# A change to a kernel

A Trainium2 kernel in raw Bass for eight cores. Each change is traced through the code before it is run; then its result is given, and at the end why.

## The inputs

From the reference program:

~~~python
kernel_name = 'mk_xattn_seq_d2_seqx_r8_3f70e7'
~~~

The reference program's inputs, by name, type and shape, before any split over the cores:

~~~text
x: float32 [32, 64, 256]
ctx_1024: float32 [32, 64, 128]
pos_1xS: int32 [1, 64]
mask_BxS_ik0: int32 [32, 64]
L0_xattn_W_mem: float32 [256, 128]
L0_xattn_W_gate: float32 [256, 512]
L0_xattn_b_gate: float32 [256]
L0_xattn_norm_w: float32 [256]
L1_xattn_ln_in_w: float32 [256]
L1_xattn_ln_post_attn_w: float32 [256]
L1_xattn_ln_post_cross_w: float32 [256]
L1_xattn_v_qkv: float32 [256, 768]
L1_xattn_l_qkv: float32 [256, 768]
L1_xattn_v_dense: float32 [256, 256]
L1_xattn_l_dense: float32 [256, 256]
L1_xattn_cq_w: float32 [256, 128]
L1_xattn_ckv_w: float32 [128, 256]
L1_xattn_cdense_w: float32 [128, 256]
L1_xattn_v_gate: float32 [256, 688]
L1_xattn_v_up: float32 [256, 688]
L1_xattn_v_down: float32 [688, 256]
L1_xattn_l_gate: float32 [256, 688]
L1_xattn_l_up: float32 [256, 688]
L1_xattn_l_down: float32 [688, 256]
~~~

## The kernel

This version passes the check below. Parts that the changes do not touch are left out, as marked.

~~~python
from contextlib import ExitStack
import concourse.bass as bass
from concourse import mybir
F32 = mybir.dt.float32
F32R = mybir.dt.float32r
I32 = mybir.dt.int32
ALU = mybir.AluOpType
ACT = mybir.ActivationFunctionType
AX_X = mybir.AxisListType.X
P = 128
B, S, D, C = 32, 64, 256, 128
CORES = 8
TOK = B * S // CORES
NT = TOK // P
KD = D // P
E = 2
HEADS = 16
HD, CHD = D // HEADS, C // HEADS
PAIRS = HEADS // 2
INNER = 688
FULL = INNER // P
LEFT = INNER - FULL * P
UP_LEFT = 64
UNITS = FULL + 1
EPS = 1e-6
MASKED = -1e30
VB, CVB = 2 * HD + 2, 2 * CHD + 2
GU = FULL * 2 * P + UP_LEFT + LEFT
QKV = 3 * D
STAGE = 8 * P
RING = 5
EPS_COL = D
AT_LN = P + S + 8
AT_TRIG = AT_LN + 3 * KD
AT_POS = AT_TRIG + 2 * HD
AT_MASK = AT_POS + S
FIXED = AT_MASK + 2 * NT
def build_program(nc, a, out):
    with ExitStack() as ctx:
        def sb(name, shape, dt=F32):
            return ctx.enter_context(nc.sbuf_tensor(name, shape, dt))
        def sem(name):
            return ctx.enter_context(nc.semaphore(name))
        def sems(name, n):
            return [sem(f"{name}{k}") for k in range(n)]
        qkv_hi, qkv_lo = sb("qkv_hi", [P, KD, E, QKV], F32R), sb("qkv_lo", [P, KD, E, QKV], F32R)
        gu_hi, gu_lo = sb("gu_hi", [P, KD * E * GU], F32R), sb("gu_lo", [P, KD * E * GU], F32R)
# ... lines 48 to 52 left out
        with (nc.sbuf_tensor("xw", [P, KD * C + KD * TOK], F32) as xw,
              nc.sbuf_tensor("cx", [P, TOK + 2 * C], F32) as cx,
              nc.sbuf_tensor("w_l0", [P, KD * D + 2 * D], F32) as w_l0,
              nc.sbuf_tensor("q0", [P, TOK], F32) as q0,
              nc.sbuf_tensor("p0", [P, 2, P], F32) as p0,
              nc.sbuf_tensor("am", [P, TOK], F32) as am,
              nc.sbuf_tensor("xn", [P, NT * D + D], F32) as xn):
            pass
        HB = 3
        hb = sb("hb", [P, HB, TOK])
        h_hi, h_lo = sb("h_hi", [P, UNITS, TOK], F32R), sb("h_lo", [P, UNITS, TOK], F32R)
        up_left = sb("up_left", [LEFT, TOK])
        t_hi, t_lo = sb("t_hi", [P, KD, E, TOK], F32R), sb("t_lo", [P, KD, E, TOK], F32R)
        f = sb("f", [P, NT, D + 1])
        res = sb("res", [P, NT, D + 1])
        sm = sb("sm", [P, NT, 2, 512])
        v_tok = sb("v_tok", [P, NT, D])
        q_t = sb("q_t", [P, NT, 2, P])
# ... lines 71 to 84 left out
        ident, causal, consts = fixed[:, 0:P], fixed[:, P:P + S], fixed[:, P + S:P + S + 8]
# ... lines 86 to 102 left out
        ps = ctx.enter_context(nc.psum_tensor("ps", [P, 8, 512], F32))
# ... lines 104 to 111 left out
        w_cdense, ln_mlp = w_late[:, at_cdense:at_cdense + D], w_late[:, at_cdense + D:]
        def SC(t, c):
            return 4 * t + c
        def G(t):
            return 4 * t + 2
        def H(t):
            return 4 * t + 3
        def unit_bank(n):
            return SC(n // 2 % NT, n % 2)
        SC0, P0T, GM, TRIG, Q0 = SC(0, 0), SC(0, 1), SC(1, 0), SC(1, 1), H(1)
        CK, CV = SC(0, 0), SC(0, 1)
        def tile(t):
            return slice(t * P, (t + 1) * P)
        def inner(n):
            return slice(0, P if n < FULL else LEFT)
        def gu_part(w, n, k=0, e=0, u=0):
            width = 2 * P if n < FULL else UP_LEFT + LEFT
            at = n * KD * E * 2 * P + (k * E + e) * width + u * P
            return w[:, at:at + min(P, width)]
        chunks = [(a["w_qkv"][k, e], P, QKV, qkv_hi[:, k, e], qkv_lo[:, k, e]) for k in range(KD) for e in range(E)]
        DENSE_CHUNK = len(chunks)
        chunks += [(a["w_dense"], P, KD * E * D, dense_hi[:, :, :].rearrange("p k n -> p (k n)"),
                    dense_lo[:, :, :].rearrange("p k n -> p (k n)"))]
        GU_CHUNK = len(chunks)
        for n in range(UNITS):
            cols = slice(n * KD * E * 2 * P, min((n + 1) * KD * E * 2 * P, KD * E * GU))
            chunks.append((a["w_gu"][:, cols], P, cols.stop - cols.start, gu_hi[:, cols], gu_lo[:, cols]))
        DOWN_CHUNK = len(chunks)
        dh, dl = (w[:, 0:FULL].rearrange("p n c -> p (n c)") for w in (down_hi, down_lo))
        for n in range(0, FULL, 2):
            cols = slice(n * E * D, min(n + 2, FULL) * E * D)
            chunks.append((a["w_down"][:, cols], P, cols.stop - cols.start, dh[:, cols], dl[:, cols]))
        chunks.append((a["w_down_left"], LEFT, E * D, down_hi[0:LEFT, FULL], down_lo[0:LEFT, FULL]))
        def turn(n):
            return n // RING + 1
        def down_chunk(n):
            return DOWN_CHUNK + (n // 2 if n < FULL else (FULL + 1) // 2)
        xw_in, cx_in, gxf_in, gate_m_in, b_in, xn_in, late_in = (
            sem(n) for n in "xw_in cx_in gxf_in gate_m_in b_in xn_in late_in".split())
        stored = sem("stored")
        raw_in, w_hi_r, w_lo_r = (sems(n, RING) for n in "raw_in w_hi_r w_lo_r".split())
        zeroed, filled, scale_r, cq_w_r = sem("zeroed"), sem("filled"), sem("scale_r"), sem("cq_w_r")
# ... lines 154 to 170 left out
        ctxt_mm, ctx_hi_r, ctx_lo_r, dense_mm, x2_v, x2_r = (
            sem(n) for n in "ctxt_mm ctx_hi_r ctx_lo_r dense_mm x2_v x2_r".split())
        x2t_mm, x2t_r, cq_mm, cq_r = sem("x2t_mm"), sem("x2t_r"), sem("cq_mm"), sem("cq_r")
        cctxt_mm, cctxt_r, cd_mm, x3_r = sem("cctxt_mm"), sem("cctxt_r"), sem("cd_mm"), sem("x3_r")
        mi_r, mi_hi_r, mi_lo_r, mit_hi_mm, mit_lo_mm, mit_hi_r, mit_lo_r = (
            sem(n) for n in "mi_r mi_hi_r mi_lo_r mit_hi_mm mit_lo_mm mit_hi_r mit_lo_r".split())
        gu_mm, th_r, tg_r, h_r, h_hi_r, h_lo_r, down_mm, y_v, y_r = (
            sem(n) for n in "gu_mm th_r tg_r h_r h_hi_r h_lo_r down_mm y_v y_r".split())
        def f32(ap):
            return ap.bitcast(F32)
        block = ctx.enter_context(nc.Block())
        @block.sync
        def _(sp):
            def load_chunk(n):
                src, rows, cols = chunks[n][:3]
                if n >= RING:
                    sp.wait_ge(w_lo_r[n % RING], turn(n - RING))
                sp.dma_start(stage[0:rows, n % RING, 0:cols], src).then_inc(raw_in[n % RING], 16)
            sp.dma_start(xw[:, :], a["xw"]).then_inc(xw_in, 16)
            sp.dma_start(cx[:, :], a["cx"]).then_inc(cx_in, 16)
            sp.dma_start(gxf[:, :], a["gxf"]).then_inc(gxf_in, 16)
            sp.dma_start(w_l0[:, 0:KD * D + D], a["w_gate_m"]).then_inc(gate_m_in, 16)
            sp.dma_start(b_row[:, :], a["b_gate"]).then_inc(b_in, 16)
            load_chunk(0)
            load_chunk(1)
            sp.dma_start(xn[:, :], a["xn"]).then_inc(xn_in, 16)
            load_chunk(2)
            load_chunk(3)
            sp.dma_start(w_late[:, :], a["w_late"]).then_inc(late_in, 16)
            for n in range(4, len(chunks)):
                load_chunk(n)
            for t in range(NT):
                sp.wait_ge(y_r, t + 1)
                sp.dma_start(out[t], y[:, t, :]).then_inc(stored, 16)
            sp.wait_ge(stored, 16 * NT)
        @block.scalar
        def _(act):
            def copy(out_, in_, scale=1.0):
                return act.activation(out_, in_, ACT.Copy, scale=scale)
            def split_chunk(n):
                _, rows, cols, hi, _ = chunks[n]
                act.wait_ge(raw_in[n % RING], 16 * turn(n))
                copy(hi, stage[0:rows, n % RING, 0:cols]).then_inc(w_hi_r[n % RING], 1)
            def squares(n, t):
                return (sm[:, t, 0, :], sm[:, t, 1, :], kblk[:, t].rearrange("p m e n -> p (m e n)"),
                        vblk[:, t].rearrange("p b h c -> p (b h c)"))[n]
            def mean_square(n, t, x, width):
                act.activation(squares(n, t)[:, 0:width], x[:, t, 0:width],
                               ACT.Square, scale=float(D) ** -0.5,
                               accum_out=mean_sq[:, n, t:t + 1]).then_inc(sq_r[n], 1)
            def ck_blocks():
                act.wait_ge(ck_mm, 1)
                for m in range(4):
                    last = copy(ckblk[:, m, :], ps[:, CK, 0:TOK], consts[:, 2 + m:3 + m])
                last.then_inc(ck_r, 1)
            def q0_out():
                act.wait_ge(q0_mm, 1)
                copy(q0[:, :], ps[:, Q0, 0:TOK], float(D) ** -0.5).then_inc(q0_r, 1)
            def exp0():
                act.wait_ge(low0_r, 1)
                act.activation(p0[:, 0, :], p0[:, 0, :], ACT.Exp).then_inc(exp0_r, 1)
            def gm_out():
                act.wait_ge(gm_mm, 1)
                copy(w_ctx[:, D:2 * D], ps[:, GM, 0:D]).then_inc(gm_r, 1)
            def p0_t_out():
                act.wait_ge(p0t_mm, 1)
                copy(p0[:, 1, :], ps[:, P0T, 0:P]).then_inc(p0t_r, 1)
            def am_out(t):
                act.wait_ge(am_mm, t + 1)
                copy(am[:, tile(t)], ps[:, H(t), 0:P]).then_inc(am_r, 1)
            def trig_out():
                act.wait_ge(trig_mm, 1)
                copy(trig[:, :, :], ps[:, TRIG, 0:2 * HD]).then_inc(trig_r, 1)
            def mask_tables():
                act.wait_ge(gxf_in, 16)
                copy(ident_r[:, :], ident)
                copy(causal_r[:, :], causal).then_inc(mask_set, 1)
            def diagonals(t):
                act.wait_ge(picks, 1)
                for e in range(E):
                    last = copy(diag[:, t, e, :], ident, pick[:, e, t:t + 1])
                last.then_inc(diag_r, 1)
            def gate(t):
                act.wait_ge(mcz_mm, t + 1)
                act.activation(f[:, t, 0:D], ps[:, G(t), D:2 * D], ACT.Tanh, scale=0.5).then_inc(tanh_r, 1)
            def squares_f(t):
                act.wait_ge(fused, t + 1)
                mean_square(0, t, f, D + 1)
            def squares_g(t):
                act.wait_ge(g_r, t + 1)
                mean_square(1, t, res, D)
            def split_ft(t):
                act.wait_ge(ft_mm, t + 1)
                act.wait_ge(scale_r, 1)
                for k in range(KD):
                    copy(t_hi[:, k, :, tile(t)], ps[:, H(t), k * E * P:(k + 1) * E * P].rearrange("p (e n) -> p e n", e=E),
                         qkv_scale[:, k:k + 1]).then_inc(ft_hi, 1)
            def trig_scale(t):
                act.wait_ge(rms_r[1], t + 1)
                if t == 0:
                    act.wait_ge(trig_r, 1)
                copy(trig_s[:, t], trig[:, :, :], rms[:, 1, t:t + 1]).then_inc(trigs_r, 1)
            def residual(t):
                act.wait_ge(rms_r[0], t + 1)
                copy(res[:, t, 0:D], res[:, t, 0:D], rms[:, 0, t:t + 1]).then_inc(x1_r, 1)
            def values_out(t):
                act.wait_ge(v_mm, t + 1)
                act.wait_ge(rms_r[1], t + 1)
                copy(v_tok[:, t, :], ps[:, H(t), 0:D], rms[:, 1, t:t + 1]).then_inc(v_r, 1)
            def fill_vblk(t):
                act.wait_ge(v_r, t + 1)
                v = v_tok[:, t, :].rearrange("p (h e c) -> p h e c", h=PAIRS, e=2)
                for b in range(2):
                    for e in range(2):
                        last = copy(vblk[64 * e:64 * e + 64, t, b, :, e * HD:(e + 1) * HD], v[64 * b:64 * b + 64, :, e, :])
                last.then_inc(vb_r, 1)
            def q_out(t):
                act.wait_ge(qt_mm, t + 1)
                copy(q_t[:, t, :, :], ps[:, G(t), 0:2 * P]).then_inc(qt_r, 1)
            def probs(t, k, c):
                act.wait_ge(low_r[k], 2 * t + c + 1)
                if k == 1:
                    act.wait_ge(rms_r[2], t + 1)
                x = sm[:, t, c, :]
                act.activation(x, x, ACT.Exp, scale=float(HD) ** -0.5 if k == 0 else rms[:, 2, t:t + 1]
                               ).then_inc(exp_r[k], 1)
            def probs_t_out(t, k, c):
                act.wait_ge(pt_mm[k], 2 * t + c + 1)
                copy(sm[:, t, c, :], ps[:, SC(t, c), :]).then_inc(pt_r[k], 1)
            def ctx_t_out(t):
                act.wait_ge(ctxt_mm, t + 1)
                copy(ctx_hi[:, t], ps[:, G(t), 0:D].rearrange("p (k n) -> p k n", k=KD)).then_inc(ctx_hi_r, 1)
            def squares_x2(t):
                act.wait_ge(x2_r, t + 1)
                mean_square(2, t, res, D + 1)
            def x2_t_out(t):
                act.wait_ge(x2t_mm, t + 1)
                copy(x2_t[:, t], ps[:, G(t), 0:D]).then_inc(x2t_r, 1)
            def cq_out(t):
                act.wait_ge(cq_mm, t + 1)
                copy(cq_t[:, t, :], ps[:, G(t), 2 * P:3 * P], float(CHD) ** -0.5).then_inc(cq_r, 1)
            def cctx_t_out(t):
                act.wait_ge(cctxt_mm, t + 1)
                copy(cctx_t[:, t, :], ps[:, G(t), 3 * P:4 * P]).then_inc(cctxt_r, 1)
            def squares_x3(t):
                act.wait_ge(cd_mm, t + 1)
                act.activation(squares(3, t)[:, 0:D + 1], ps[:, H(t), 0:D + 1], ACT.Square, scale=float(D) ** -0.5,
                               accum_out=mean_sq[:, 3, t:t + 1]).then_inc(sq_r[3], 1)
            def mi_high(t):
                act.wait_ge(mi_r, t + 1)
                act.wait_ge(rms_r[3], t + 1)
                copy(mi_hi[:, t, :], f[:, t, 0:D], rms[:, 3, t:t + 1]).then_inc(mi_hi_r, 1)
            def mi_high_out(t):
                act.wait_ge(mit_hi_mm, t + 1)
                copy(t_hi[:, :, :, tile(t)], ps[:, G(t), :].rearrange("p (k e n) -> p k e n", k=KD, e=E)
                     ).then_inc(mit_hi_r, 1)
            def tanh_unit(n):
                act.wait_ge(gu_mm, n + 1)
                if n >= HB:
                    act.wait_ge(h_lo_r, n + 1 - HB)
                r = inner(n)
                if n == FULL:
                    copy(up_left[:, :], ps[UP_LEFT:UP_LEFT + LEFT, unit_bank(n), 0:TOK])
                act.activation(hb[r, n % HB, :], ps[r, unit_bank(n), 0:TOK], ACT.Tanh, scale=0.5).then_inc(th_r, 1)
            def split_h(n):
                act.wait_ge(h_r, n + 1)
                r = inner(n)
                copy(h_hi[r, n, :], hb[r, n % HB, :]).then_inc(h_hi_r, 1)
            act.preload_act_table(ACT.Exp)
            q0_out()
            exp0()
            diagonals(0)
            diagonals(1)
            gm_out()
# ... lines 345 to 402 left out
            cctx_t_out(1)
            squares_x3(1)
            mi_high(1)
            mi_high_out(1)
            split_chunk(8)
            split_chunk(9)
            tanh_unit(0)
            split_chunk(10)
            tanh_unit(1)
            split_chunk(11)
            split_h(0)
            tanh_unit(2)
            split_chunk(12)
            split_h(1)
            tanh_unit(3)
            split_chunk(13)
            split_h(2)
            tanh_unit(4)
            split_chunk(14)
            split_h(3)
            tanh_unit(5)
            split_h(4)
            split_h(5)
        @block.vector
        def _(dve):
            def split_hi(n):
                _, rows, cols, hi, _ = chunks[n]
                dve.wait_ge(raw_in[n % RING], 16 * turn(n))
                dve.tensor_copy(hi, stage[0:rows, n % RING, 0:cols]).then_inc(w_hi_r[n % RING], 1)
            def split_lo(n):
                _, rows, cols, hi, lo = chunks[n]
                dve.wait_ge(w_hi_r[n % RING], turn(n))
                dve.tensor_tensor(lo, stage[0:rows, n % RING, 0:cols], f32(hi), ALU.subtract).then_inc(w_lo_r[n % RING], 1)
            def lo_part(out_, full, hi_part):
                return dve.tensor_tensor(out_, full, f32(hi_part), ALU.subtract)
            def weighted_sum(out_, in0, factor, in1):
                return dve.scalar_tensor_tensor(out=out_, in0=in0, scalar=factor, in1=in1, op0=ALU.mult, op1=ALU.add)
            def idle_zeros():
                dve.memset(f32(idle[:, :]), 0.0).then_inc(idle_set, 1)
            def fixed_columns():
                for x in (f, res):
                    dve.memset(x[:, :, EPS_COL:EPS_COL + 1], (EPS * D) ** 0.5)
                dve.memset(ones_row[:, :], 1.0).then_inc(zeroed, 1)
            def ones_in_blocks():
                dve.wait_ge(zeroed, 2)
                for e in range(2):
                    dve.memset(vblk[64 * e:64 * e + 64, :, :, :, 2 * HD + e:2 * HD + e + 1], 1.0)
                    last = dve.memset(cvblk[64 * e:64 * e + 64, :, :, :, 2 * CHD + e:2 * CHD + e + 1], 1.0)
                last.then_inc(filled, 1)
            def softmax0_and_picks():
# ... lines 453 to 457 left out
                dve.tensor_tensor(p, sc0, top0[:, :].unsqueeze(2).to_broadcast([P, NT, S]),
                                  ALU.subtract).then_inc(low0_r, 1)
                dve.wait_ge(gxf_in, 16)
                dve.tensor_scalar(mask_is1[:, :, :], mask_in, 1.0, None, ALU.is_equal).then_inc(is1, 1)
                dve.wait_ge(is1, 1)
                dve.scalar_tensor_tensor(out=pick[:, 0, :], in0=mask_is1[:, 0, :], scalar=consts[:, 6:7],
                                         in1=mask_is1[:, 1, :], op0=ALU.mult, op1=ALU.mult).then_inc(pick_v, 1)
                dve.wait_ge(exp0_r, 1)
                dve.tensor_reduce(sum0[:, 0, :], p, AX_X, ALU.add).then_inc(sum0_r, 1)
                dve.wait_ge(pick_v, 1)
                dve.tensor_scalar(pick[:, 1, :], pick[:, 0, :], -1.0, 1.0, ALU.mult, ALU.add).then_inc(picks, 1)
                dve.wait_ge(sum0_r, 1)
                dve.reciprocal(sum0[:, 1, :], sum0[:, 0, :]).then_inc(inv0_r, 1)
                dve.wait_ge(picks, 1)
                dve.tensor_scalar(pick_half[:, :, :], pick[:, :, :], 0.5, None, ALU.mult).then_inc(half_r, 1)
                dve.wait_ge(inv0_r, 1)
                dve.tensor_tensor(p, p, sum0[:, 1, :].unsqueeze(2).to_broadcast([P, NT, S]), ALU.mult).then_inc(p0_r, 1)
            def positions():
                dve.wait_ge(gxf_in, 16)
                dve.tensor_copy(pos_f[:, :], pos_i).then_inc(pos_done, 1)
                dve.wait_ge(pos_done, 1)
                dve.tensor_scalar(pos_neg[:, :], pos_f[:, :], 0.0, float(S), ALU.is_lt, ALU.mult).then_inc(pos_done, 1)
                dve.wait_ge(pos_done, 2)
                dve.tensor_tensor(pos_f[:, :], pos_f[:, :], pos_neg[:, :], ALU.add).then_inc(pos_done, 1)
                dve.wait_ge(pos_done, 3)
                dve.tensor_scalar(pos_f[:, :], pos_f[:, :], 0.0, float(S - 1), ALU.max, ALU.min).then_inc(pos_done, 1)
                dve.wait_ge(pos_done, 4)
                dve.tensor_scalar(onehot[:, :, :], pos_f[:, :].unsqueeze(1).to_broadcast([S, 2, S]),
                                  consts[0:S, 7:8], None, ALU.is_equal).then_inc(pos_done, 1)
            def fuse(t):
                x = f[:, t, 0:D]
                dve.wait_ge(tanh_r, t + 1)
                dve.scalar_tensor_tensor(out=x, in0=x, scalar=1.0, in1=ps[:, G(t), 0:D],
                                         op0=ALU.add, op1=ALU.mult).then_inc(gated, 1)
                dve.wait_ge(gated, t + 1)
                dve.wait_ge(xn_in, 16)
                weighted_sum(x, x, 0.5, x_tok[:, t, :]).then_inc(fused, 1)
            def weigh(t):
                dve.wait_ge(fused, t + 1)
                dve.wait_ge(xn_in, 16)
                dve.tensor_tensor(res[:, t, 0:D], f[:, t, 0:D], norm0, ALU.mult).then_inc(g_r, 1)
# ... lines 499 to 505 left out
            def rotary(t, part):
# ... lines 507 to 517 left out
                last.then_inc(rope_parts, 1)
                dve.wait_ge(rope_parts, 2 * t + (1 if part else 2))
                dve.tensor_tensor(ra, ra, rb, ALU.add).then_inc(k_rope if part else q_rope, 1)
            def k_out(t):
                dve.wait_ge(kt_mm, t + 1)
                k = ps[:, H(t), D:2 * D].rearrange("p (m n) -> p m n", m=2)
                dve.tensor_tensor(kblk[:, t], k.unsqueeze(2).to_broadcast([P, 2, 2, P]),
                                  consts[:, 0:2].unsqueeze(1).unsqueeze(3).to_broadcast([P, 2, 2, P]), ALU.mult).then_inc(kb_r, 1)
            def less_top(t, k, c):
                src = ps[:, SC(t, c), :].rearrange("p (g s) -> p g s", s=S)
# ... lines 528 to 532 left out
                dve.tensor_tensor(to, src, highest.unsqueeze(2).to_broadcast([P, 8, S]),
                                  ALU.subtract).then_inc(low_r[k], 1)
            def context(t, k):
                width, block_, to = ((HD, VB, ctx_n), (CHD, CVB, cctx_n))[k]
                dve.wait_ge(pv_mm[k], t + 1)
                pv = ps[:, H(t), 0:PAIRS * block_].rearrange("p (h c) -> p h c", c=block_)
                dve.reciprocal(inv[:, t, :, :], pv[:, :, 2 * width:block_]).then_inc(inv_r[k], 1)
                dve.wait_ge(inv_r[k], t + 1)
                to = to[:, t, :].rearrange("p (h e c) -> p h e c", h=PAIRS, e=2)
# ... lines 542 to 553 left out
            def ctx_t_low(t):
                dve.wait_ge(ctx_hi_r, t + 1)
                lo_part(ctx_lo[:, t], ps[:, G(t), 0:D].rearrange("p (k n) -> p k n", k=KD), ctx_hi[:, t]).then_inc(ctx_lo_r, 1)
            def add_dense(t):
                dve.wait_ge(x1_r, t + 1)
# ... lines 559 to 563 left out
            def x3_weigh(t):
                dve.wait_ge(sq_r[3], t + 1)
                dve.wait_ge(late_in, 16)
                dve.tensor_tensor(f[:, t, 0:D], ps[:, H(t), 0:D], ln_mlp, ALU.mult).then_inc(mi_r, 1)
            def x3_out(t):
                dve.wait_ge(sq_r[3], t + 1)
                dve.tensor_copy(res[:, t, 0:D], ps[:, H(t), 0:D]).then_inc(x3_r, 1)
            def mi_low(t):
                dve.wait_ge(mi_hi_r, t + 1)
                dve.scalar_tensor_tensor(out=mi_lo[:, t, :], in0=f[:, t, 0:D], scalar=rms[:, 3, t:t + 1],
                                         in1=f32(mi_hi[:, t, :]), op0=ALU.mult, op1=ALU.subtract).then_inc(mi_lo_r, 1)
            def mi_low_out(t):
                dve.wait_ge(mit_lo_mm, t + 1)
                dve.tensor_copy(t_lo[:, :, :, tile(t)], ps[:, H(t), :].rearrange("p (k e n) -> p k e n", k=KD, e=E)
                                ).then_inc(mit_lo_r, 1)
            def mlp(n):
                r = inner(n)
                bank, h = ps[r, unit_bank(n), :], hb[r, n % HB, :]
                dve.wait_ge(th_r, n + 1)
                dve.scalar_tensor_tensor(out=h, in0=h, scalar=1.0, in1=bank[:, 0:TOK],
                                         op0=ALU.add, op1=ALU.mult).then_inc(tg_r, 1)
                dve.wait_ge(tg_r, n + 1)
                up = bank[:, TOK:2 * TOK] if n < FULL else up_left[:, :]
                dve.tensor_tensor(h, h, up, ALU.mult).then_inc(h_r, 1)
            def result(t):
                dve.wait_ge(half_r, 1)
                dve.wait_ge(down_mm, t + 1)
                weighted_sum(res[:, t, 0:D], ps[:, H(t), 0:D], pick_half[:, 0, t:t + 1], res[:, t, 0:D]).then_inc(y_v, 1)
                dve.wait_ge(y_v, t + 1)
                second = ps[:, H(t), D:2 * D]
                if t == NT - 1:
                    second = ps[:, G(t), 0:D]
                    dve.wait_ge(down_mm, t + 2)
                weighted_sum(y[:, t, :], second, pick_half[:, 1, t:t + 1], res[:, t, 0:D]).then_inc(y_r, 1)
            idle_zeros()
            fixed_columns()
# ... lines 600 to 639 left out
            mi_low_out(0)
            context(1, 1)
            x3_weigh(1)
            x3_out(1)
            mi_low(1)
            mi_low_out(1)
            mlp(0)
            mlp(1)
            mlp(2)
            mlp(3)
            mlp(4)
            mlp(5)
            result(0)
            result(1)
        @block.gpsimd
        def _(pool):
            def split_lo(n):
                _, rows, cols, hi, lo = chunks[n]
                pool.wait_ge(w_hi_r[n % RING], turn(n))
                pool.tensor_tensor(lo, stage[0:rows, n % RING, 0:cols], f32(hi), ALU.subtract).then_inc(w_lo_r[n % RING], 1)
            def root(n, t):
                pool.wait_ge(sq_r[n], t + 1)
                pool.tensor_tensor(rms[:, n, t:t + 1], mean_sq[:, n, t:t + 1], minus_half[:, :], ALU.pow
                                   ).then_inc(rms_r[n], 1)
            def root_both(t):
                pool.wait_ge(sq_r[0], t + 1)
                pool.wait_ge(sq_r[1], t + 1)
                pool.tensor_scalar(both[:, t:t + 1], mean_sq[:, 0, t:t + 1], EPS, mean_sq[:, 1, t:t + 1],
                                   ALU.mult, ALU.add).then_inc(vsum_r, 1)
                pool.wait_ge(vsum_r, t + 1)
                pool.tensor_tensor(rms[:, 1, t:t + 1], both[:, t:t + 1], minus_half[:, :], ALU.pow
                                   ).then_inc(rms_r[1], 1)
            def h_low(n):
                r = inner(n)
                pool.wait_ge(h_hi_r, n + 1)
                pool.tensor_tensor(h_lo[r, n, :], hb[r, n % HB, :], f32(h_hi[r, n, :]), ALU.subtract).then_inc(h_lo_r, 1)
            def zero_blocks():
                pool.memset(minus_half[:, :], -0.5)
                pool.memset(vblk[:, :, :, :, :], 0.0)
                pool.memset(cvblk[:, :, :, :, :], 0.0).then_inc(zeroed, 1)
            def qkv_scales():
                pool.wait_ge(gxf_in, 16)
                pool.tensor_tensor(qkv_scale[:, :], ln[:, 0, :], ln[:, 2, :], ALU.mult).then_inc(scale_r, 1)
            def cross_q_weights():
                pool.wait_ge(late_in, 16)
                for k in range(KD):
                    last = pool.tensor_tensor(w_cq[:, k * C:(k + 1) * C], w_cq[:, k * C:(k + 1) * C],
                                              ln[:, 1, k:k + 1].to_broadcast([P, C]), ALU.mult)
                last.then_inc(cq_w_r, 1)
# ... lines 689 to 700 left out
            split_lo(7)
            root(3, 0)
            root(3, 1)
            split_lo(8)
            split_lo(9)
            split_lo(10)
            h_low(0)
            split_lo(11)
            h_low(1)
            split_lo(12)
            h_low(2)
            split_lo(13)
            h_low(3)
            split_lo(14)
            h_low(4)
            h_low(5)
        @block.tensor
        def _(pe):
            def mm(o, lhs, rhs, start=True, stop=True):
                return pe.matmul(o, lhs, rhs, start=start, stop=stop, skip_group_check=True)
            def product(o, lh, ll, rh, rl, start=False, stop=False):
                mm(o, lh, rh, start, False)
                mm(o, lh, rl, False, False)
                return mm(o, ll, rh, False, stop)
            def keep_warm(n, bank):
                for _ in range(n):
                    mm(ps[:, bank, 0:2 * P], idle[:, 0:P], idle[:, :])
            def gate_bias(t):
                pe.wait_ge(zeroed, 2)
                pe.wait_ge(b_in, 16)
                mm(ps[:, G(t), D:2 * D], ones_row[:, :], b_row[:, :], False, False)
            def q0_product():
                pe.wait_ge(xw_in, 16)
                for k in range(KD):
                    last = mm(ps[:, Q0, 0:TOK], w_mem[:, k * C:(k + 1) * C], x_t[:, k, :], k == 0, k == KD - 1)
                last.then_inc(q0_mm, 1)
            def gm_product():
                pe.wait_ge(gate_m_in, 16)
                for k in range(KD):
                    last = mm(ps[:, GM, 0:D], w_mem[:, k * C:(k + 1) * C], w_gate_m[:, k * D:(k + 1) * D], k == 0, k == KD - 1)
                last.then_inc(gm_mm, 1)
            def trig_product():
                pe.wait_ge(pos_done, 5)
                mm(ps[:, TRIG, 0:2 * HD], onehot[:, :, :], trig_tab).then_inc(trig_mm, 1)
            def gate_x(t, k):
                pe.wait_ge(gxf_in, 16)
                z = ps[:, G(t), D:2 * D]
                mm(z, x_t[:, k, tile(t)], w_gate_x[:, k * D:(k + 1) * D], k == 0, False)
# ... lines 749 to 756 left out
            def probs0_t():
                pe.wait_ge(p0_r, 1)
                pe.transpose(ps[:, P0T, 0:P], p0[:, 0, :], ident).then_inc(p0t_mm, 1)
            def attend0():
                pe.wait_ge(p0t_r, 1)
# ... lines 762 to 766 left out
            def context_gate(t):
                pe.wait_ge(gm_r, 1)
                pe.wait_ge(am_r, t + 1)
                mm(ps[:, G(t), :], am[:, tile(t)], w_ctx, False, True).then_inc(mcz_mm, 1)
            def ctx_kv():
                pe.wait_ge(late_in, 16)
# ... lines 773 to 777 left out
            def fused_t(t):
                pe.wait_ge(fused, t + 1)
                pe.wait_ge(diag_r, t + 1)
                for k in range(KD):
                    last = mm(ps[:, H(t), k * E * P:(k + 1) * E * P], f[:, t, k * P:(k + 1) * P], f32(diag[:, t]))
                last.then_inc(ft_mm, 1)
            def qkv_high(t, k):
                pe.wait_ge(ft_hi, KD * t + k + 1)
                for e in range(E):
                    pe.wait_ge(w_lo_r[(k * E + e) % RING], turn(k * E + e))
                    mm(ps[:, G(t), :], t_hi[:, k, e, tile(t)], qkv_hi[:, k, e, 0:2 * D], k + e == 0, False)
                    mm(ps[:, G(t), :], t_hi[:, k, e, tile(t)], qkv_lo[:, k, e, 0:2 * D], False, False)
            def qkv_low(t):
                for k in range(KD):
                    pe.wait_ge(ft_lo, KD * t + k + 1)
                    for e in range(E):
                        last = mm(ps[:, G(t), :], t_lo[:, k, e, tile(t)], qkv_hi[:, k, e, 0:2 * D], False, k + e == KD + E - 2)
                last.then_inc(qk_mm, 1)
# ... lines 796 to 817 left out
            def queries_t(t):
                pe.wait_ge(q_rope, t + 1)
                for i in range(2):
                    last = pe.transpose(ps[:, G(t), i * P:(i + 1) * P], sm[:, t, 0, i * P:(i + 1) * P], ident)
                last.then_inc(qt_mm, 1)
# ... lines 823 to 847 left out
            def probs_t(t, k, c):
                pe.wait_ge(exp_r[k], 2 * t + c + 1)
                for i in range(4):
                    last = pe.transpose(ps[:, SC(t, c), i * P:(i + 1) * P], sm[:, t, c, i * P:(i + 1) * P], ident)
                last.then_inc(pt_mm[k], 1)
# ... lines 853 to 868 left out
            def context_t(t):
                pe.wait_ge(ctx_r[0], t + 1)
                for k in range(KD):
                    last = pe.transpose(ps[:, G(t), k * P:(k + 1) * P], ctx_n[:, t, k * P:(k + 1) * P], ident)
                last.then_inc(ctxt_mm, 1)
            def dense(t):
                pe.wait_ge(w_lo_r[DENSE_CHUNK % RING], turn(DENSE_CHUNK))
                pe.wait_ge(ctx_hi_r, t + 1)
                for k in range(KD):
# ... lines 878 to 883 left out
            def cross_input_t(t):
                pe.wait_ge(x2_r, t + 1)
                for k in range(KD):
                    last = pe.transpose(ps[:, G(t), k * P:(k + 1) * P], res[:, t, k * P:(k + 1) * P], ident)
                last.then_inc(x2t_mm, 1)
            def cross_q(t):
                pe.wait_ge(x2t_r, t + 1)
                pe.wait_ge(cq_w_r, 1)
                for k in range(KD):
                    last = mm(ps[:, G(t), 2 * P:3 * P], w_cq[:, k * C:(k + 1) * C], x2_t[:, t, k, :], k == 0, k == KD - 1)
                last.then_inc(cq_mm, 1)
            def cross_context_t(t):
                pe.wait_ge(ctx_r[1], t + 1)
                pe.transpose(ps[:, G(t), 3 * P:4 * P], cctx_n[:, t, :], ident).then_inc(cctxt_mm, 1)
            def cross_residual(t):
                pe.wait_ge(ctx_r[1], t + 1)
                pe.wait_ge(x2_r, t + 1)
                mm(ps[:, H(t), 0:D + 1], ident, res[:, t, :], True, False)
            def cross_dense(t):
                pe.wait_ge(cctxt_r, t + 1)
                mm(ps[:, H(t), 0:D], cctx_t[:, t, :], w_cdense, False, True).then_inc(cd_mm, 1)
            def mlp_input_t(t):
                pe.wait_ge(mi_hi_r, t + 1)
                for k in range(KD):
                    last = mm(ps[:, G(t), k * E * P:(k + 1) * E * P], mi_hi[:, t, k * P:(k + 1) * P], diag[:, t])
                last.then_inc(mit_hi_mm, 1)
                pe.wait_ge(mi_lo_r, t + 1)
                pe.wait_ge(x3_r, t + 1)
                for k in range(KD):
                    last = mm(ps[:, H(t), k * E * P:(k + 1) * E * P], mi_lo[:, t, k * P:(k + 1) * P], diag[:, t])
                last.then_inc(mit_lo_mm, 1)
            def gate_up(n):
                pe.wait_ge(w_lo_r[(GU_CHUNK + n) % RING], turn(GU_CHUNK + n))
                if n == 0:
                    pe.wait_ge(mit_hi_r, NT)
                if n >= 4:
                    pe.wait_ge(h_r, n - 3)
                for low in range(2):
                    if low and n == 0:
                        pe.wait_ge(mit_lo_r, NT)
                    for u in range(2 if n < FULL else 1):
                        width = P if n < FULL else UP_LEFT + LEFT
                        o = ps[0:width, unit_bank(n), u * TOK:(u + 1) * TOK]
                        for k in range(KD):
                            for e in range(E):
                                hi, lo = gu_part(gu_hi, n, k, e, u), gu_part(gu_lo, n, k, e, u)
                                if low:
                                    last = mm(o, hi, t_lo[:, k, e, :], False, k + e == KD + E - 2)
                                else:
                                    mm(o, hi, t_hi[:, k, e, :], u + k + e == 0, False)
                                    mm(o, lo, t_hi[:, k, e, :], False, False)
                last.then_inc(gu_mm, 1)
            def down(t):
                parts = [(H(t), slice(0, E * D))] if t < NT - 1 else [(H(t), slice(0, D)), (G(t), slice(D, E * D))]
                for bank, cols in parts:
                    for n in range(UNITS):
                        if t == 0:
                            pe.wait_ge(w_lo_r[down_chunk(n) % RING], turn(down_chunk(n)))
                            pe.wait_ge(h_lo_r, n + 1)
                        r = inner(n)
                        last = product(ps[:, bank, 0:cols.stop - cols.start], h_hi[r, n, tile(t)], h_lo[r, n, tile(t)],
                                       down_hi[r, n, cols], down_lo[r, n, cols], n == 0, n == UNITS - 1)
                    last.then_inc(down_mm, 1)
            pe.wait_ge(idle_set, 1)
            keep_warm(12, H(0))
# ... lines 949 to 1012 left out
            values(1, 1, 1)
            mlp_input_t(0)
            cross_context_t(1)
            cross_residual(1)
            cross_dense(1)
            mlp_input_t(1)
            gate_up(0)
            gate_up(1)
            gate_up(2)
            gate_up(3)
            gate_up(4)
            gate_up(5)
            down(0)
            down(1)
def kernel(**inputs):
    import numpy as np
    import concourse.bacc as bacc
    from concourse.bass_utils import run_bass_kernel_spmd as run
    v = {n: np.ascontiguousarray(x) for n, x in inputs.items()}
    def by_k(w):
        return w.reshape(-1, P, w.shape[1]).transpose(1, 0, 2).reshape(P, -1)
# ... lines 1034 to 1038 left out
    split = {
        "xw": np.concatenate([w_mem, x_t], axis=2),
        "cx": np.concatenate([cx.transpose(0, 2, 1), ctx_tok], axis=2),
        "xn": np.concatenate([x.reshape(CORES, NT, P, D).transpose(0, 2, 1, 3).reshape(CORES, P, NT * D),
                              np.broadcast_to(v["L0_xattn_norm_w"], (CORES, P, D))], axis=2),
    }
# ... lines 1045 to 1047 left out
    w_qkv = np.concatenate([v[f"L1_xattn_{e}_qkv"] for e in experts], axis=1).reshape(KD, P, E, QKV).transpose(0, 2, 1, 3)
    w_dense = by_k(np.concatenate([v[f"L1_xattn_{e}_dense"] for e in experts], axis=1))
    w_late = np.concatenate([v["L1_xattn_ckv_w"], by_k(v["L1_xattn_cq_w"]), v["L1_xattn_cdense_w"],
                             np.broadcast_to(v["L1_xattn_ln_post_attn_w"], (P, D))], axis=1)
    w_gu = np.zeros((P, KD * E * GU), np.float32)
    for e, name in enumerate(experts):
        for u, (kind, left) in enumerate((("gate", 0), ("up", UP_LEFT))):
            w = v[f"L1_xattn_{name}_{kind}"].reshape(KD, P, INNER)
            for k in range(KD):
                for n in range(FULL):
                    at = n * KD * E * 2 * P + (k * E + e) * 2 * P + u * P
                    w_gu[:, at:at + P] = w[k, :, n * P:(n + 1) * P]
                at = FULL * KD * E * 2 * P + (k * E + e) * (UP_LEFT + LEFT) + left
                w_gu[:, at:at + LEFT] = w[k, :, FULL * P:]
    downs = np.concatenate([v[f"L1_xattn_{e}_down"] for e in experts], axis=1)
    ln = np.stack([v[n].reshape(KD, P).T for n in ("L1_xattn_ln_in_w", "L1_xattn_ln_post_cross_w",
                                                   "L0_xattn_norm_w")], axis=1)
    p = np.arange(P)
    fixed = np.zeros((P, FIXED), np.float32)
    fixed[:, 0:P] = np.eye(P)
# ... lines 1068 to 1091 left out
    a = {n: nc.dram_tensor(f"in_{n}", x.shape, mybir.dt.from_np(x.dtype), kind="ExternalInput").ap()
         for n, x in {**shared, **per_core[0]}.items()}
    out = nc.dram_tensor("out_y", (NT, P, D), F32, kind="ExternalOutput").ap()
# ... lines 1095 to 1099 left out
~~~

## The check

Each version is built for the chip and then run in the instruction-level simulator with its race detector on. The run must end, and the outputs must be finite and agree with the reference within bounds. A version can fail by a data race, a semaphore race, a deadlock, NaN or inf, wrong values, a read of memory that it has not written, or a refusal by the build. The simulator fills memory that was never written with NaN and refuses most reads of bytes that still belong to an earlier tile.

## Change 1, to the kernel above

~~~diff
--- before.py
+++ after.py
@@ -20,12 +20,13 @@
 INNER = 688
 FULL = INNER // P
 LEFT = INNER - FULL * P
-UP_LEFT = 64
 UNITS = FULL + 1
+WIDE = 2 * P
+PARTS = tuple(min(WIDE, INNER - at) for at in range(0, INNER, WIDE))
 EPS = 1e-6
 MASKED = -1e30
 VB, CVB = 2 * HD + 2, 2 * CHD + 2
-GU = FULL * 2 * P + UP_LEFT + LEFT
+GU = 2 * INNER
 QKV = 3 * D
 STAGE = 8 * P
 RING = 5
@@ -58,10 +59,8 @@
               nc.sbuf_tensor("am", [P, TOK], F32) as am,
               nc.sbuf_tensor("xn", [P, NT * D + D], F32) as xn):
             pass
-        HB = 3
-        hb = sb("hb", [P, HB, TOK])
+        h = sb("h", [P, NT, INNER])
         h_hi, h_lo = sb("h_hi", [P, UNITS, TOK], F32R), sb("h_lo", [P, UNITS, TOK], F32R)
-        up_left = sb("up_left", [LEFT, TOK])
         t_hi, t_lo = sb("t_hi", [P, KD, E, TOK], F32R), sb("t_lo", [P, KD, E, TOK], F32R)
         f = sb("f", [P, NT, D + 1])
         res = sb("res", [P, NT, D + 1])
@@ -116,25 +115,31 @@
             return 4 * t + 2
         def H(t):
             return 4 * t + 3
-        def unit_bank(n):
-            return SC(n // 2 % NT, n % 2)
+        def part_bank(t, j):
+            return (SC(t, 0), SC(t, 1), G(t))[j]
+        def turned_bank(t, j):
+            return (H(t), SC(t, 0), SC(t, 1))[j]
         SC0, P0T, GM, TRIG, Q0 = SC(0, 0), SC(0, 1), SC(1, 0), SC(1, 1), H(1)
         CK, CV = SC(0, 0), SC(0, 1)
         def tile(t):
             return slice(t * P, (t + 1) * P)
         def inner(n):
             return slice(0, P if n < FULL else LEFT)
-        def gu_part(w, n, k=0, e=0, u=0):
-            width = 2 * P if n < FULL else UP_LEFT + LEFT
-            at = n * KD * E * 2 * P + (k * E + e) * width + u * P
-            return w[:, at:at + min(P, width)]
+        def blocks_of(j):
+            return range(2 * j, 2 * j + (2 if j < len(PARTS) - 1 else UNITS - 2 * j))
+        def gu_part(w, j, k, e):
+            width = 2 * PARTS[j]
+            at = KD * E * 2 * WIDE * j + (k * E + e) * width
+            return w[:, at:at + width]
         chunks = [(a["w_qkv"][k, e], P, QKV, qkv_hi[:, k, e], qkv_lo[:, k, e]) for k in range(KD) for e in range(E)]
         DENSE_CHUNK = len(chunks)
         chunks += [(a["w_dense"], P, KD * E * D, dense_hi[:, :, :].rearrange("p k n -> p (k n)"),
                     dense_lo[:, :, :].rearrange("p k n -> p (k n)"))]
         GU_CHUNK = len(chunks)
-        for n in range(UNITS):
-            cols = slice(n * KD * E * 2 * P, min((n + 1) * KD * E * 2 * P, KD * E * GU))
+        for j, width in enumerate(PARTS):
+          for k in range(KD):
+            at = KD * E * 2 * WIDE * j + k * E * 2 * width
+            cols = slice(at, at + E * 2 * width)
             chunks.append((a["w_gu"][:, cols], P, cols.stop - cols.start, gu_hi[:, cols], gu_lo[:, cols]))
         DOWN_CHUNK = len(chunks)
         dh, dl = (w[:, 0:FULL].rearrange("p n c -> p (n c)") for w in (down_hi, down_lo))
@@ -144,6 +149,17 @@
         chunks.append((a["w_down_left"], LEFT, E * D, down_hi[0:LEFT, FULL], down_lo[0:LEFT, FULL]))
         def turn(n):
             return n // RING + 1
+        def h_part(t, j):
+            return h[:, t, j * WIDE:j * WIDE + PARTS[j]]
+        def part_count(t, j):
+            return t * len(PARTS) + j + 1
+        def turned_parts(t, j):
+            bank = ps[:, turned_bank(t, j), 0:2 * P].rearrange("p (n c) -> p n c", c=P)
+            n = 2 * j
+            if j < len(PARTS) - 1:
+                return [(h_hi[:, n:n + 2, tile(t)], h_lo[:, n:n + 2, tile(t)], bank)]
+            return [(h_hi[:, n, tile(t)], h_lo[:, n, tile(t)], bank[:, 0]),
+                    (h_hi[0:LEFT, n + 1, tile(t)], h_lo[0:LEFT, n + 1, tile(t)], bank[0:LEFT, 1])]
         def down_chunk(n):
             return DOWN_CHUNK + (n // 2 if n < FULL else (FULL + 1) // 2)
         xw_in, cx_in, gxf_in, gate_m_in, b_in, xn_in, late_in = (
@@ -174,8 +190,8 @@
         cctxt_mm, cctxt_r, cd_mm, x3_r = sem("cctxt_mm"), sem("cctxt_r"), sem("cd_mm"), sem("x3_r")
         mi_r, mi_hi_r, mi_lo_r, mit_hi_mm, mit_lo_mm, mit_hi_r, mit_lo_r = (
             sem(n) for n in "mi_r mi_hi_r mi_lo_r mit_hi_mm mit_lo_mm mit_hi_r mit_lo_r".split())
-        gu_mm, th_r, tg_r, h_r, h_hi_r, h_lo_r, down_mm, y_v, y_r = (
-            sem(n) for n in "gu_mm th_r tg_r h_r h_hi_r h_lo_r down_mm y_v y_r".split())
+        gu_mm, ht_mm, th_r, tg_r, h_r, h_hi_r, h_lo_r, down_mm, y_v, y_r = (
+            sem(n) for n in "gu_mm ht_mm th_r tg_r h_r h_hi_r h_lo_r down_mm y_v y_r".split())
         def f32(ap):
             return ap.bitcast(F32)
         block = ctx.enter_context(nc.Block())
@@ -324,18 +340,14 @@
                 act.wait_ge(mit_hi_mm, t + 1)
                 copy(t_hi[:, :, :, tile(t)], ps[:, G(t), :].rearrange("p (k e n) -> p k e n", k=KD, e=E)
                      ).then_inc(mit_hi_r, 1)
-            def tanh_unit(n):
-                act.wait_ge(gu_mm, n + 1)
-                if n >= HB:
-                    act.wait_ge(h_lo_r, n + 1 - HB)
-                r = inner(n)
-                if n == FULL:
-                    copy(up_left[:, :], ps[UP_LEFT:UP_LEFT + LEFT, unit_bank(n), 0:TOK])
-                act.activation(hb[r, n % HB, :], ps[r, unit_bank(n), 0:TOK], ACT.Tanh, scale=0.5).then_inc(th_r, 1)
-            def split_h(n):
-                act.wait_ge(h_r, n + 1)
-                r = inner(n)
-                copy(h_hi[r, n, :], hb[r, n % HB, :]).then_inc(h_hi_r, 1)
+            def tanh_part(t, j):
+                act.wait_ge(gu_mm, part_count(t, j))
+                act.activation(h_part(t, j), ps[:, part_bank(t, j), 0:PARTS[j]], ACT.Tanh, scale=0.5).then_inc(th_r, 1)
+            def split_h(t, j):
+                act.wait_ge(ht_mm, part_count(t, j))
+                for hi, _, turned in turned_parts(t, j):
+                    last = copy(hi, turned)
+                last.then_inc(h_hi_r, 1)
             act.preload_act_table(ACT.Exp)
             q0_out()
             exp0()
@@ -406,23 +418,23 @@
             mi_high_out(1)
             split_chunk(8)
             split_chunk(9)
-            tanh_unit(0)
             split_chunk(10)
-            tanh_unit(1)
             split_chunk(11)
-            split_h(0)
-            tanh_unit(2)
             split_chunk(12)
-            split_h(1)
-            tanh_unit(3)
             split_chunk(13)
-            split_h(2)
-            tanh_unit(4)
             split_chunk(14)
-            split_h(3)
-            tanh_unit(5)
-            split_h(4)
-            split_h(5)
+            tanh_part(0, 0)
+            tanh_part(0, 1)
+            tanh_part(0, 2)
+            split_h(0, 0)
+            split_h(0, 1)
+            split_h(0, 2)
+            tanh_part(1, 0)
+            tanh_part(1, 1)
+            tanh_part(1, 2)
+            split_h(1, 0)
+            split_h(1, 1)
+            split_h(1, 2)
         @block.vector
         def _(dve):
             def split_hi(n):
@@ -576,15 +588,18 @@
                 dve.wait_ge(mit_lo_mm, t + 1)
                 dve.tensor_copy(t_lo[:, :, :, tile(t)], ps[:, H(t), :].rearrange("p (k e n) -> p k e n", k=KD, e=E)
                                 ).then_inc(mit_lo_r, 1)
-            def mlp(n):
-                r = inner(n)
-                bank, h = ps[r, unit_bank(n), :], hb[r, n % HB, :]
-                dve.wait_ge(th_r, n + 1)
-                dve.scalar_tensor_tensor(out=h, in0=h, scalar=1.0, in1=bank[:, 0:TOK],
+            def mlp(t, j):
+                x, width, bank = h_part(t, j), PARTS[j], ps[:, part_bank(t, j), :]
+                dve.wait_ge(th_r, part_count(t, j))
+                dve.scalar_tensor_tensor(out=x, in0=x, scalar=1.0, in1=bank[:, 0:width],
                                          op0=ALU.add, op1=ALU.mult).then_inc(tg_r, 1)
-                dve.wait_ge(tg_r, n + 1)
-                up = bank[:, TOK:2 * TOK] if n < FULL else up_left[:, :]
-                dve.tensor_tensor(h, h, up, ALU.mult).then_inc(h_r, 1)
+                dve.wait_ge(tg_r, part_count(t, j))
+                dve.tensor_tensor(x, x, bank[:, width:2 * width], ALU.mult).then_inc(h_r, 1)
+            def h_low(t, j):
+                dve.wait_ge(h_hi_r, part_count(t, j))
+                for hi, lo, turned in turned_parts(t, j):
+                    last = lo_part(lo, turned, hi)
+                last.then_inc(h_lo_r, 1)
             def result(t):
                 dve.wait_ge(half_r, 1)
                 dve.wait_ge(down_mm, t + 1)
@@ -643,12 +658,18 @@
             x3_out(1)
             mi_low(1)
             mi_low_out(1)
-            mlp(0)
-            mlp(1)
-            mlp(2)
-            mlp(3)
-            mlp(4)
-            mlp(5)
+            mlp(0, 0)
+            mlp(0, 1)
+            mlp(0, 2)
+            h_low(0, 0)
+            h_low(0, 1)
+            h_low(0, 2)
+            mlp(1, 0)
+            mlp(1, 1)
+            mlp(1, 2)
+            h_low(1, 0)
+            h_low(1, 1)
+            h_low(1, 2)
             result(0)
             result(1)
         @block.gpsimd
@@ -669,10 +690,6 @@
                 pool.wait_ge(vsum_r, t + 1)
                 pool.tensor_tensor(rms[:, 1, t:t + 1], both[:, t:t + 1], minus_half[:, :], ALU.pow
                                    ).then_inc(rms_r[1], 1)
-            def h_low(n):
-                r = inner(n)
-                pool.wait_ge(h_hi_r, n + 1)
-                pool.tensor_tensor(h_lo[r, n, :], hb[r, n % HB, :], f32(h_hi[r, n, :]), ALU.subtract).then_inc(h_lo_r, 1)
             def zero_blocks():
                 pool.memset(minus_half[:, :], -0.5)
                 pool.memset(vblk[:, :, :, :, :], 0.0)
@@ -704,16 +721,10 @@
             split_lo(8)
             split_lo(9)
             split_lo(10)
-            h_low(0)
             split_lo(11)
-            h_low(1)
             split_lo(12)
-            h_low(2)
             split_lo(13)
-            h_low(3)
             split_lo(14)
-            h_low(4)
-            h_low(5)
         @block.tensor
         def _(pe):
             def mm(o, lhs, rhs, start=True, stop=True):
@@ -912,34 +923,35 @@
                 for k in range(KD):
                     last = mm(ps[:, H(t), k * E * P:(k + 1) * E * P], mi_lo[:, t, k * P:(k + 1) * P], diag[:, t])
                 last.then_inc(mit_lo_mm, 1)
-            def gate_up(n):
-                pe.wait_ge(w_lo_r[(GU_CHUNK + n) % RING], turn(GU_CHUNK + n))
-                if n == 0:
-                    pe.wait_ge(mit_hi_r, NT)
-                if n >= 4:
-                    pe.wait_ge(h_r, n - 3)
-                for low in range(2):
-                    if low and n == 0:
-                        pe.wait_ge(mit_lo_r, NT)
-                    for u in range(2 if n < FULL else 1):
-                        width = P if n < FULL else UP_LEFT + LEFT
-                        o = ps[0:width, unit_bank(n), u * TOK:(u + 1) * TOK]
-                        for k in range(KD):
-                            for e in range(E):
-                                hi, lo = gu_part(gu_hi, n, k, e, u), gu_part(gu_lo, n, k, e, u)
-                                if low:
-                                    last = mm(o, hi, t_lo[:, k, e, :], False, k + e == KD + E - 2)
-                                else:
-                                    mm(o, hi, t_hi[:, k, e, :], u + k + e == 0, False)
-                                    mm(o, lo, t_hi[:, k, e, :], False, False)
+            def gate_up(t, j):
+                pe.wait_ge(mit_hi_r, t + 1)
+                o = ps[:, part_bank(t, j), 0:2 * PARTS[j]]
+                for k in range(KD):
+                    n = GU_CHUNK + KD * j + k
+                    pe.wait_ge(w_lo_r[n % RING], turn(n))
+                    for e in range(E):
+                        mm(o, t_hi[:, k, e, tile(t)], gu_part(gu_hi, j, k, e), k + e == 0, False)
+                        mm(o, t_hi[:, k, e, tile(t)], gu_part(gu_lo, j, k, e), False, False)
+                pe.wait_ge(mit_lo_r, t + 1)
+                for k in range(KD):
+                    for e in range(E):
+                        last = mm(o, t_lo[:, k, e, tile(t)], gu_part(gu_hi, j, k, e), False, k + e == KD + E - 2)
                 last.then_inc(gu_mm, 1)
+            def turn_h(t, j):
+                pe.wait_ge(h_r, part_count(t, j))
+                for n in blocks_of(j):
+                    r = inner(n)
+                    width, at = r.stop, (n - 2 * j) * P
+                    last = pe.transpose(ps[0:width, turned_bank(t, j), at:at + P], h[:, t, n * P:n * P + width], ident)
+                last.then_inc(ht_mm, 1)
             def down(t):
                 parts = [(H(t), slice(0, E * D))] if t < NT - 1 else [(H(t), slice(0, D)), (G(t), slice(D, E * D))]
                 for bank, cols in parts:
                     for n in range(UNITS):
                         if t == 0:
                             pe.wait_ge(w_lo_r[down_chunk(n) % RING], turn(down_chunk(n)))
-                            pe.wait_ge(h_lo_r, n + 1)
+                        if bank == H(t) and n % 2 == 0:
+                            pe.wait_ge(h_lo_r, part_count(t, n // 2))
                         r = inner(n)
                         last = product(ps[:, bank, 0:cols.stop - cols.start], h_hi[r, n, tile(t)], h_lo[r, n, tile(t)],
                                        down_hi[r, n, cols], down_lo[r, n, cols], n == 0, n == UNITS - 1)
@@ -1016,12 +1028,18 @@
             cross_residual(1)
             cross_dense(1)
             mlp_input_t(1)
-            gate_up(0)
-            gate_up(1)
-            gate_up(2)
-            gate_up(3)
-            gate_up(4)
-            gate_up(5)
+            gate_up(0, 0)
+            gate_up(0, 1)
+            gate_up(0, 2)
+            turn_h(0, 0)
+            turn_h(0, 1)
+            turn_h(0, 2)
+            gate_up(1, 0)
+            gate_up(1, 1)
+            gate_up(1, 2)
+            turn_h(1, 0)
+            turn_h(1, 1)
+            turn_h(1, 2)
             down(0)
             down(1)
 def kernel(**inputs):
@@ -1051,14 +1069,12 @@
                              np.broadcast_to(v["L1_xattn_ln_post_attn_w"], (P, D))], axis=1)
     w_gu = np.zeros((P, KD * E * GU), np.float32)
     for e, name in enumerate(experts):
-        for u, (kind, left) in enumerate((("gate", 0), ("up", UP_LEFT))):
+        for u, kind in enumerate(("gate", "up")):
             w = v[f"L1_xattn_{name}_{kind}"].reshape(KD, P, INNER)
             for k in range(KD):
-                for n in range(FULL):
-                    at = n * KD * E * 2 * P + (k * E + e) * 2 * P + u * P
-                    w_gu[:, at:at + P] = w[k, :, n * P:(n + 1) * P]
-                at = FULL * KD * E * 2 * P + (k * E + e) * (UP_LEFT + LEFT) + left
-                w_gu[:, at:at + LEFT] = w[k, :, FULL * P:]
+                for j, width in enumerate(PARTS):
+                    at = KD * E * 2 * WIDE * j + ((k * E + e) * 2 + u) * width
+                    w_gu[:, at:at + width] = w[k, :, j * WIDE:j * WIDE + width]
     downs = np.concatenate([v[f"L1_xattn_{e}_down"] for e in experts], axis=1)
     ln = np.stack([v[n].reshape(KD, P).T for n in ("L1_xattn_ln_in_w", "L1_xattn_ln_post_cross_w",
                                                    "L0_xattn_norm_w")], axis=1)
~~~

### Trace

1. Hunks in order.
 - Constants: `UP_LEFT` goes. `PARTS` = (256, 256, 176) and `GU` = 1376 (was 5·256+64+48 = 1392).
 - Buffers: `hb` (3072 B) and `up_left` (1024 B) go; `h` [128, 2, 688] (5504 B) comes first after the freed block.
 - Bank helpers: `part_bank`, `turned_bank`, `blocks_of`, new `gu_part`, six `w_gu` chunks by (j, k).
 - Helpers `h_part`, `part_count`, `turned_parts`; new semaphore `ht_mm`.
 - ACT: `tanh_part`, `split_h` from PSUM, chunks 8 to 14 split first.
 - DVE: `mlp(t, j)` and `h_low(t, j)`.
 - Pool: `h_low` removed.
 - PE: tokens on the output partitions in `gate_up(t, j)`, new `turn_h`, changed waits in `down`.
 - Host: new `w_gu` packing.

2. Do host columns, chunks and reads agree? The host writes at 2048j + ((k·2+e)·2+u)·width. `gu_part` reads at 2048j + (k·2+e)·2·width, for 2·width columns. For j=0, k=0, e=1 both start at 512, gate 512:768 and up 768:1024. For j=2, k=1, e=1 they start at 4096+3·352 = 5152 and end at 5504 = KD·E·GU. Chunks: j=0 gives 0:1024 and 1024:2048; j=2 gives 4096:4800 and 4800:5504. No gap remains, and 1024 columns fit `STAGE` = 1024.

3. Does the chunk numbering survive? 4 qkv + 1 dense + 6 (three parts, two k) + 3 down + 1 left = 15, numbers 0 to 14 as in the calls. `DOWN_CHUNK` stays 11. `n = GU_CHUNK + KD * j + k` runs 5 to 10: n=5 waits `w_lo_r[0]` ≥ 2, n=7 waits `w_lo_r[2]` ≥ 2, n=10 waits `w_lo_r[0]` ≥ 3. Values only rise, so the repeated waits for t=1 are already met.

4. Aliasing under the freed block. Its bytes: xw 0–3072, cx –5120, w_l0 –9216, q0 –10240, p0 –11264, am –12288, xn –15360. Before, `hb`, `h_hi`, `h_lo` ended at 15360 and `up_left` at 16384. Now `h` 0–5504, `h_hi` –11648, `h_lo` –17792. Could an earlier live buffer such as `t_hi` or `f` now fall on xn? `t_hi` starts at 17792, above 15360, so only the three late buffers overlap. `h` is first written by `tanh_part(0, 0)` after `gu_mm` ≥ 1, behind every early PE read of xw, cx and w_l0, matmuls completing in order. `h_hi` lands on p0 after `ht_mm`; p0's printed uses lead through `p0_r` and `p0t_r` into that PE stream. `h_lo` lands on xn, whose printed readers `fuse` and `weigh` are on DVE and feed `fused` and `g_r`, long upstream of `h_hi_r`.

5. Space. Growth is 5504−4096 = 1408 B, less 2·64·4 = 512 B for the two `gu` buffers: net +896 B. The total cannot be formed, since allocations in lines 48 to 52 and 71 to 84 are left out. This remains a small unseen risk.

6. `gate_up(0, 0)` operands: stationary `t_hi[:, k, e, tile(0)]` 128×128, moving 512 columns, output one whole bank. This is the shape of `qkv_high`. Part 2 has 352 columns. The start flag is set only at k=e=0 on the hi matmul and covers the bank; all later ones accumulate, and stop comes at k+e = 2, the last low one. The low half of t times the hi weights is included as before.

7. The waits went from `mit_hi_r` ≥ NT to ≥ t+1. Is that enough for bank reuse? t=0 writes banks 0, 1, 2. Bank 2's last reader is `mi_high_out(0)`, which raises `mit_hi_r` to 1. Banks 0 and 1 were last read by the attention copies for t=0, which lie upstream of the x3 and mi chain in ACT order and through `ctx_r[1]`. Meanwhile ACT and DVE may be on `mi_high_out(1)` (bank 6) and `mi_low_out(1)` (bank 7), different banks. For t=1 banks 4, 5, 6 are covered likewise by `mit_hi_r` ≥ 2.

8. `turn_h(0, 0)` waits `h_r` ≥ 1 and writes bank 3. Its last reader `mi_low_out(0)` is closed by `pe.wait_ge(mit_lo_r, t + 1)`. `turn_h(0, 1)` writes bank 0 with `h_r` ≥ 2; the tanh and both DVE reads of bank 0 ended at `h_r` = 1. `turn_h(0, 2)` writes bank 1 with `h_r` ≥ 3, after part 1 ended at 2. For t=1: bank 7 with `h_r` ≥ 4, bank 4 with ≥ 5, bank 5 with ≥ 6.

9. Shapes of the transposes: `blocks_of(0)` = 0, 1; `blocks_of(1)` = 2, 3; `blocks_of(2)` = range(4, 6). Block 5 reads `h[:, t, 640:688]`, [128, 48], and writes `ps[0:48, bank, 128:256]`. `in.T @ identity` gives [48, 128]. A second transpose clears the bank's written bits, not its data, so block 4 stays. `turned_parts` reads exactly `bank[0:LEFT, 1]`, so partitions 48 to 127 of stale data are not taken.

10. ACT and DVE on one bank: `split_h(0, 0)` reads bank 3 after `ht_mm` ≥ 1; `h_low(0, 0)` reads it after `h_hi_r` ≥ 1, while ACT goes on to bank 0. Then `h_low(0, 1)` is on bank 0 and ACT on bank 1. At `tanh_part(1, 0)` ACT is on bank 4 and DVE at most on bank 1. Each DVE op has one PSUM input and its outputs are SBUF. In `mlp` the in-place second op has its `tg_r` wait, counts 1 to 6.

11. `down(0)` writes bank 3 after `h_lo_r` ≥ 1, which follows `h_low(0, 0)` and so `split_h(0, 0)`. It waits ≥ 2 at n=2 and ≥ 3 at n=4. `down(1)` waits 4, 5, 6 for bank 7. Its second pass goes to bank 6 without those waits: the values are already awaited, and the readers `tanh_part(1, 2)` and `mlp(1, 2)` ended with `h_r` = 6, awaited in `turn_h(1, 2)`. `result(1)` reads banks 7 and 6 at `down_mm` ≥ 2 and ≥ 3.

12. Deadlock? ACT runs chunks 8 to 14 before any tanh. Chunk 14 needs its load, which needs `w_lo_r` of chunk 9, from Pool, which now waits only for `w_hi_r` and `sq_r[3]`, set earlier on ACT. PE gate parts 0–2 need no tanh. ACT then does three tanhs, DVE three `mlp`, PE three turns, ACT three splits, DVE three lows. PE's `gate_up(1, 0)` comes after turns that need only `h_r` ≤ 3. The t=1 round repeats it. No cycle.

13. Removed waits: `h_lo_r` protected the three-slot `hb`; `h` has a distinct place per (t, j). `h_r, n - 3` guarded the bank reuse between `gate_up` calls, now absent. Pool's `h_low` went with its wait; the new producer of `h_lo_r` is DVE alone. The value (tanh(g/2)+1)·g·up still gets its half from `pick_half`. Tanh shares a set with Exp, and no new function arises.

14. Omitted bodies such as `values`, `cross_scores` and `less_top` are not guessed at. Weighing: no fault was found. The riskiest new access is the transpose into a just-read gate bank, closed by `pe.wait_ge(h_r, part_count(t, j))`. Remaining doubts are the 896 bytes and unseen lines. The forecast is that the version should pass.

Verdict before the run: it passes the check (chance of passing: 88 in 100).

### Result

The version passed the check.

## Why change 1 passed

A near version deadlocked:

~~~text
DeadlockException: Deadlock detected!
simulate(): machine quiescent with 50 timeline(s) still parked — deadlock:
  core 0 I-1045: parked on SemWait { wait: SyncWait { sync_type: semaphore, id: 118, ant_name: Some("w_lo_r0"), wait_mode: sem_ge_imm, wait_value: Some(3), wait_reg: None }, receive_overhead_ns: 29 }
  core 0 I-260: parked on SemWait { wait: SyncWait { sync_type: semaphore, id: 226, ant_name: Some("gu_mm"), wait_mode: sem_ge_imm, wait_value: Some(3), wait_reg: None }, receive_overhead_ns: 8 }
[cut]
~~~

From that version to this one:

~~~diff
--- before.py
+++ after.py
@@ -419,4 +419,9 @@
             split_chunk(8)
             split_chunk(9)
+            split_chunk(10)
+            split_chunk(11)
+            split_chunk(12)
+            split_chunk(13)
+            split_chunk(14)
             tanh_part(0, 0)
             tanh_part(0, 1)
@@ -425,12 +430,7 @@
             split_h(0, 1)
             split_h(0, 2)
-            split_chunk(10)
             tanh_part(1, 0)
-            split_chunk(11)
             tanh_part(1, 1)
-            split_chunk(12)
             tanh_part(1, 2)
-            split_chunk(13)
-            split_chunk(14)
             split_h(1, 0)
             split_h(1, 1)
@@ -662,10 +662,10 @@
             mlp(0, 1)
             mlp(0, 2)
+            h_low(0, 0)
+            h_low(0, 1)
+            h_low(0, 2)
             mlp(1, 0)
             mlp(1, 1)
             mlp(1, 2)
-            h_low(0, 0)
-            h_low(0, 1)
-            h_low(0, 2)
             h_low(1, 0)
             h_low(1, 1)
@@ -1032,10 +1032,10 @@
             gate_up(0, 1)
             gate_up(0, 2)
+            turn_h(0, 0)
+            turn_h(0, 1)
+            turn_h(0, 2)
             gate_up(1, 0)
             gate_up(1, 1)
             gate_up(1, 2)
-            turn_h(0, 0)
-            turn_h(0, 1)
-            turn_h(0, 2)
             turn_h(1, 0)
             turn_h(1, 1)
~~~

The easiest place to break is the order of ACT's queue around chunk 10. Each `gate_up(t, j)` reads the chunks `GU_CHUNK + KD * j + k`, so `gate_up(0, 2)` reads 9 and 10. For n=10 it waits `w_lo_r[0]` ≥ `turn(10)` = 3. Pool's `split_lo(10)` supplies that count after `w_hi_r`, which ACT's `split_chunk(10)` raises.

In the near version `split_chunk(10)` stood behind `tanh_part(0, 2)`, which waits `gu_mm` ≥ 3, the increment that ends `gate_up(0, 2)`. ACT runs its queue in order, so the cycle is ACT, PE, Pool, ACT. The message fits: in the printed code only a `gate_up` that reads chunk 10 waits for `w_lo_r0` ≥ 3, so I-1045 is PE, and only `tanh_part(0, 2)` waits for `gu_mm` ≥ 3, so I-260 is ACT's tanh.

Here `split_chunk(10)` follows `split_chunk(9)`, ahead of every tanh. Chunks 11 to 14 may also go first: their loads wait only for `w_lo_r` of chunks 6 to 9, and none of those waits for a tanh. The deciding rule, that a wait must not stand ahead of its own supplier in an in-order queue, comes from the code's waits and from the Trainium skill's PSUM page on strict FIFO queues. The moved `turn_h` and `h_low` calls do not enter this cycle.

In the kernel before the change `split_chunk(10)` stood between `tanh_unit(0)` and `tanh_unit(1)`, and `gate_up(0)` needed only chunk 5.

The trace in hindsight. The forecast was right. Step 12 decided it: ACT splits chunks 8 to 14 before any tanh, and chunk 14's load needs only chunk 9's `w_lo_r`. Step 3 had the count that matters, `w_lo_r[0]` ≥ 3 for n=10, but step 12 did not link it to `gate_up(0, 2)`, so the near cycle was closed without being named. Step 4's early uses, and step 7's claim on the last readers of banks 0 and 1, rested partly on left-out lines. The pass settles the space doubt of step 5 and shows no race in the simulator there; a chip was not run.

To carry over. When a change regroups weight chunks so that one matmul group needs several, list for each group the last chunk it reads, and check that the engine splitting that chunk does so before its own wait for that group's result.
